# A change to a kernel

A Trainium2 kernel in Tile. Each change is traced through the code before it is run; then its result is given, and at the end why.

## The inputs

The reference program's inputs, by name, type and shape:

~~~text
x: float32 [8, 256, 32, 32]
L0_conv_ln_w: float32 [4, 256]
L0_conv_ln_b: float32 [4, 256]
L0_conv_in_proj_w: float32 [4, 1024, 256]
L0_conv_conv_w: float32 [4, 512, 4]
L0_conv_conv_b: float32 [4, 512]
L0_conv_x_proj_w: float32 [4, 48, 512]
L0_conv_dt_proj_w: float32 [4, 512, 16]
L0_conv_dt_proj_b: float32 [4, 512]
L0_conv_A_log: float32 [4, 512, 16]
L0_conv_D: float32 [4, 512]
L0_conv_out_proj_w: float32 [4, 256, 512]
L0_conv_se_w1: float32 [64, 256]
L0_conv_se_b1: float32 [64]
L0_conv_se_w2: float32 [256, 64]
L0_conv_se_b2: float32 [256]
L0_conv_bn_w: float32 [256]
L0_conv_bn_b: float32 [256]
L1_conv_w_proj: float32 [256, 768]
L1_conv_b_proj: float32 [768]
L1_conv_w_out: float32 [256, 256]
L1_conv_b_out: float32 [256]
L2_conv_Wq: float32 [256, 256]
L2_conv_bq: float32 [256]
L2_conv_Wk: float32 [256, 256]
L2_conv_bk: float32 [256]
L2_conv_Wv: float32 [256, 256]
L2_conv_bv: float32 [256]
L2_conv_gamma: float32 [1]
L3_conv_Wq: float32 [256, 256]
L3_conv_bq: float32 [256]
L3_conv_Wk: float32 [256, 256]
L3_conv_bk: float32 [256]
L3_conv_Wv: float32 [256, 256]
L3_conv_bv: float32 [256]
L3_conv_Wo: float32 [256, 256]
L3_conv_bo: float32 [256]
~~~

## The kernel

This version passes the check below. Parts that the changes do not touch are left out, as marked.

~~~python
import math
from contextlib import ExitStack
from itertools import chain
import numpy as np
import concourse.bass as bass
import concourse.tile as tile
from concourse import mybir
from concourse._compat import with_exitstack
from concourse.masks import make_identity
F32 = mybir.dt.float32
AF = mybir.ActivationFunctionType
ALU = mybir.AluOpType
AX = mybir.AxisListType
PSUM = bass.MemoryType.PSUM
DRAM = bass.MemoryType.DRAM
P = 128
B, C, HW = 8, 256, 1024
CT = C // P
T = 512
NCH = HW // T
NL, DI, DS, DTR, K = 4, 512, 16, 16, 4
DT = DI // P
NG = 2
TT = HW // P
H = P // 2
NB = T // P
NGR = DS // NG
X_B, X_C, XP = 32, 96, 112
V_CW, V_CB, V_DB, V_AL, V_D, V_LW, V_LB, V_N = 0, 16, 20, 24, 88, 92, 94, 96
G_SEB2, G_BNW, G_BNB, G_BQ1, G_BK1, G_BO1, G_BQ2, G_BK2, G_BQ3, G_BK3, G_BO3, G_N = range(0, 24, 2)
class InOrder:
    def __init__(self, tc, engine):
        self.tc, self.engine = tc, engine
    def __getattr__(self, name):
        def call(*args, **kwargs):
            return self.tc.keep_in_program_order(getattr(self.engine, name)(*args, **kwargs))
        return call
class Engines:
    def __init__(self, tc):
        nc = tc.nc
        self.tensor, self.vector, self.scalar, self.gpsimd = (InOrder(tc, e) for e in (nc.tensor, nc.vector, nc.scalar, nc.gpsimd))
        self.sync = nc.sync
LAG_Y = 3
PARTS = ("ct", "a", "bx0", "da0", "y", "z", "bx1", "da1", "b", "hc", "c", "d")
BESIDE_SCAN = (
    ("weights", 2, (0, 0, 0, 11)),
    ("onward", 1, (1, 8, 8, 8, 8, 13, 19, 25, 27, 31, 35, 35, 41, 45, 46, 51)),
    ("turn", 1, (46, 49, 57, 58)),
    ("outward", -1, (6, 13, 16, 20, 23, 30, 32, 33, 35, 41, 48, 50, 53, 53, 57)),
    ("inward", 2, (0, 0, 3, 10, 15, 19, 19, 29, 29, 34, 39, 39, 44, 44, 44, 46, 49, 59, 63)),
)
DIAGONALS = (12, 24, 36, 39, 44, 48, 52, 56)
LAST_ON_VECTOR = (2, 1)
PROLOGUE = "WIIWIZZZWIWWIIIIIIIIIIIIIIIJOJOJOGJOJJOGJOOOJOOJJJTGCOGOJOGCGOJJOOTJDGJJJGTJT"
def mamba_phase(tc, ctx, a, spill, ident, gvec, stats):
    nc = Engines(tc)
    cst = ctx.enter_context(tc.tile_pool(name="m_cst", bufs=1))
    wp = ctx.enter_context(tc.tile_pool(name="m_w", bufs=1))
    wk1 = ctx.enter_context(tc.tile_pool(name="m_wk1", bufs=1))
    wk2 = ctx.enter_context(tc.tile_pool(name="m_wk2", bufs=2))
    wk5 = ctx.enter_context(tc.tile_pool(name="m_wk5", bufs=5))
    wk3 = ctx.enter_context(tc.tile_pool(name="m_wk3", bufs=3))
    dgp = ctx.enter_context(tc.tile_pool(name="m_dg", bufs=NGR + 2))
    dap = ctx.enter_context(tc.tile_pool(name="m_da", bufs=8))
    drp = ctx.enter_context(tc.tile_pool(name="m_dr", bufs=3, space=DRAM))
    dr1 = ctx.enter_context(tc.tile_pool(name="m_dr1", bufs=1, space=DRAM))
    ps_b = ctx.enter_context(tc.tile_pool(name="m_psb", bufs=2, space=PSUM))
    ps_y = ctx.enter_context(tc.tile_pool(name="m_psy", bufs=1, space=PSUM))
    ps_m = ctx.enter_context(tc.tile_pool(name="m_psm", bufs=2, space=PSUM))
    mean_w = cst.tile([P, P], F32, name="mean_w")
    nc.gpsimd.memset(mean_w, 1.0 / C)
    eps = cst.tile([P, 1], F32, name="eps")
    nc.gpsimd.memset(eps, 1e-5)
    twin = cst.tile([P, H], F32, name="twin")
    for r in range(2):
        nc.vector.tensor_copy(twin[r * H:(r + 1) * H, :], ident[r * H:(r + 1) * H, r * H:(r + 1) * H])
    HALF = H * NB * H * NG
    diagonals = [dr1.tile([(NGR + 1) * 2 * HALF], F32, name=f"diagonals{k}") for k in range(2)]
    zero = wk1.tile([P, CT, T], F32, name="zero", tag="res")[:, 0, :]
    nc.gpsimd.memset(zero, 0.0)
    se1 = cst.tile([P, CT, 64], F32, name="se1")
    se2 = cst.tile([64, C], F32, name="se2")
    seb1 = cst.tile([64, 1], F32, name="seb1")
    seb2 = cst.tile([P, CT], F32, name="seb2")
    def clear():
        for d in diagonals:
            for g in range(NGR + 1):
                nc.sync.dma_start(d[g * 2 * HALF:(g + 1) * 2 * HALF].rearrange("(p r) -> p r", p=P), zero)
            yield
        nc.sync.dma_start(se1, a["se_w1"])
        nc.sync.dma_start(se2, a["se_w2"])
        nc.sync.dma_start(seb1, a["se_b1"])
        nc.scalar.activation(seb2, gvec[:, G_SEB2:G_SEB2 + CT], AF.Identity, scale=-1.0)
    def weights(s):
# ... lines 95 to 98 left out
        v = w["vec"] = wp.tile([P, V_N], F32, name=f"vec{l}", tag="vec", bufs=2)
        nc.sync.dma_start(v, a["m_vec"][l])
        w["in"] = wp.tile([P, CT, 2 * DI], F32, name=f"win{l}", tag="win")
        nc.sync.dma_start(w["in"], a["m_in"][l])
        yield
        w["A"] = wp.tile([P, DT * DS], F32, name=f"A{l}", tag="A", bufs=2)
# ... lines 105 to 107 left out
        w["dd"] = wp.tile([P, DT, H], F32, name=f"dd{l}", tag="dd", bufs=2)
        for j in range(DT):
            nc.gpsimd.tensor_scalar_mul(w["dd"][:, j, :], twin, v[:, V_D + j:V_D + j + 1])
        yield
        ps = ps_m.tile([P, T], F32, name=f"pib{l}", tag="mm")
# ... lines 113 to 116 left out
        w["ib"] = wp.tile([P, 2 * DT], F32, name=f"ib{l}", tag="ib")
        nc.scalar.copy(w["ib"], ps[:, :2 * DT])
        w["nb"] = wp.tile([P, DT], F32, name=f"nb{l}", tag="nb")
        nc.scalar.activation(w["nb"], w["ib"][:, :DT], AF.Identity, scale=-1.0)
        w["head"] = wp.tile([P, DT, K - 1], F32, name=f"head{l}", tag="head")
        w["cb"] = wp.tile([P, DT], F32, name=f"cb{l}", tag="cb")
        taps = v[:, V_CW:V_CW + DT * K].rearrange("p (j k) -> p k j", k=K)
        nc.gpsimd.tensor_tensor(w["head"][:, :, K - 2], taps[:, 0, :], w["nb"], ALU.mult)
        for k in range(1, K):
            nc.gpsimd.tensor_tensor(w["cb"], taps[:, 0, :] if k == 1 else w["cb"], taps[:, k, :], ALU.add)
            if k < K - 1:
                nc.gpsimd.tensor_tensor(w["head"][:, :, K - 2 - k], w["cb"], w["nb"], ALU.mult)
        nc.gpsimd.tensor_tensor(w["cb"], w["cb"], w["ib"][:, :DT], ALU.mult)
        nc.gpsimd.tensor_tensor(w["cb"], w["cb"], v[:, V_CB:V_CB + DT], ALU.add)
        yield
        for k in range(CT):
            nc.scalar.activation(w["in"][:, k, :], w["in"][:, k, :], AF.Identity, scale=v[:, V_LW + k:V_LW + k + 1])
    def x_weights(l, w):
        w["x"] = wp.tile([P, DT, XP], F32, name=f"wx{l}", tag="wx")
        nc.sync.dma_start(w["x"], a["m_x"][l])
    def dt_weights(l, w):
        w["dt"] = wp.tile([H + DTR, DI], F32, name=f"wdt{l}", tag="wdt")
        for r in range(2):
            nc.sync.dma_start(w["dt"][r * H:r * H + DTR, :], a["m_dt"][l])
    def out_weights(l, w):
        w["out"] = wp.tile([P, DT, C], F32, name=f"wo{l}", tag="wo")
        nc.sync.dma_start(w["out"], a["m_out"][l])
    def exp_ln_table():
        nc.scalar.preload_act_table_set("natural_log_exp_and_others")
    def tokens(t):
        return t.rearrange("p (b h t) -> p h b t", h=2, b=NB)
    def halves(t):
        return t.rearrange("p (h b t) -> p h b t", h=2, b=NB)
    def inward(s):
        l, u, b, c, st = s["l"], s["name"], s["b"], s["c"], s["st"]
# ... lines 152 to 156 left out
        pmu = ps_m.tile([P, T], F32, name=f"pmu{u}", tag="mm")
        for k in range(CT):
            nc.tensor.matmul(pmu, lhsT=mean_w, rhs=x[:, k, :], start=(k == 0), stop=(k == CT - 1))
        xn = wk1.tile([P, CT, T], F32, name=f"xn{u}", tag="xn")
        nc.vector.tensor_tensor(xn, x, pmu.unsqueeze(1).to_broadcast([P, CT, T]), ALU.subtract)
        yield
        sq = wk1.tile([P, CT, T], F32, name=f"sq{u}", tag="sq")
        nc.scalar.activation(sq, xn, AF.Square)
        yield
        pvar = ps_m.tile([P, T], F32, name=f"pvar{u}", tag="mm")
# ... lines 167 to 170 left out
        yield
        nc.vector.tensor_tensor(xn, xn, pvar.unsqueeze(1).to_broadcast([P, CT, T]), ALU.mult)
        yield
        def in_proj(e):
            ps = ps_m.tile([P, T], F32, name=f"pin{u}_{e}", tag="mm")
            for k in range(CT):
                nc.tensor.matmul(ps, lhsT=w["in"][:, k, e * P:(e + 1) * P], rhs=xn[:, k, :],
                                 start=(k == 0), stop=(k == CT - 1))
            return ps
        taps = w["vec"][:, V_CW:V_CW + DT * K].rearrange("p (j k) -> p j k", k=K)
        if c == 0:
            tail = st["tail"] = wk2.tile([P, DT, K - 1], F32, name=f"tail{u}", tag="tail")
            head = w["head"]
        else:
            tail = st["tail"]
            head = wk1.tile([P, DT, K - 1], F32, name=f"head{u}", tag="head")
            more = wk1.tile([P, DT, K - 1], F32, name=f"more{u}", tag="more")
            nc.gpsimd.tensor_tensor(head, tail, taps[:, :, 0:1].to_broadcast([P, DT, K - 1]), ALU.mult)
            for k in range(1, K - 1):
                n = K - 1 - k
                nc.gpsimd.tensor_tensor(more[:, :, :n], tail[:, :, k:], taps[:, :, k:k + 1].to_broadcast([P, DT, n]), ALU.mult)
                nc.gpsimd.tensor_tensor(head[:, :, :n], head[:, :, :n], more[:, :, :n], ALU.add)
        xin = s["xin"] = []
        for q in range(DT // 2):
            xin.append(wk5.tile([P, 2, T], F32, name=f"xin{u}_{q}", tag="xin"))
            for i in range(2):
                j = 2 * q + i
                ps = in_proj(j)
                nc.scalar.activation(xin[q][:, i, :], ps, AF.Identity, scale=taps[:, j, K - 1:K], bias=w["cb"][:, j:j + 1])
                if c == 0:
                    nc.scalar.copy(tail[:, j, :], ps[:, T - K + 1:])
                yield
                for k in range(K - 1):
                    n = K - 1 - k
                    nc.vector.scalar_tensor_tensor(xin[q][:, i, n:], ps[:, :T - n], taps[:, j, k:k + 1], xin[q][:, i, n:], ALU.mult, ALU.add)
                yield
            nc.gpsimd.tensor_tensor(xin[q][:, :, :K - 1], xin[q][:, :, :K - 1], head[:, 2 * q:2 * q + 2, :], ALU.add)
        sz = s["sz"] = wk3.tile([P, DT, T], F32, name=f"sz{u}", tag="sz")
        for e in range(DT):
# ... lines 210 to 212 left out
        for q in range(DT // 2):
            nc.scalar.activation(xin[q], xin[q], AF.Silu)
        nc.scalar.activation(sz, sz, AF.Silu)
        exp_ln_table()
        yield
        pp = ps_m.tile([P, T], F32, name=f"pp{u}", tag="mm")
        for i in range(DT):
            nc.tensor.matmul(pp[:XP, :], lhsT=w["x"][:, i, :], rhs=xin[i // 2][:, i % 2, :], start=(i == 0), stop=(i == DT - 1))
        proj = s["proj"] = wk1.tile([XP, T], F32, name=f"proj{u}", tag="proj")
        nc.scalar.copy(tokens(proj), halves(pp[:XP, :]))
        cd = s["cd"] = drp.tile([DS, T], F32, name=f"cdr{u}", tag="cdr")
        for h in range(2):
            nc.sync.dma_start(halves(cd)[:, h], tokens(proj[X_C:X_C + DS, :])[:, h])
        yield
    def onward(s):
        w, u, xin, proj = s["w"], s["name"], s["xin"], s["proj"]
        if "dt" not in w:
            dt_weights(s["l"], w)
        def col(i):
            return w["vec"][:, i:i + 1]
        pb = ps_m.tile([P, NB, DS], F32, name=f"pb{u}", tag="mm")
        for k in range(NB):
            nc.tensor.transpose(pb[:, k, :], proj[X_B:X_B + DS, k * P:(k + 1) * P], ident[X_B:X_B + DS, X_B:X_B + DS])
        bt = s["bt"] = wk1.tile([P, NB, DS], F32, name=f"bt{u}", tag="bt")
        nc.scalar.copy(bt, pb)
        scatter(s)
        yield
        s["dt"], s["dtx"], s["dtxT"], s["dg"] = [], [], [], []
        for q in range(DT // 2):
            dt = wk3.tile([P, 2, T], F32, name=f"dt{u}_{q}", tag="dt")
            s["dt"].append(dt)
            e = wk1.tile([P, 2, T], F32, name=f"e{u}_{q}", tag="e")
            pds = [ps_m.tile([P, T], F32, name=f"pd{u}_{q}_{r}", tag="mm") for r in range(2)]
            for r in range(2):
                i = 2 * q + r
                nc.tensor.matmul(pds[r], lhsT=w["dt"][r * H:r * H + DTR, i * P:(i + 1) * P], rhs=tokens(proj[r * H:r * H + DTR, :]),
                                 start=True, stop=True)
            for r in range(2):
                nc.scalar.activation(e[:, r, :], pds[r], AF.Abs, bias=col(V_DB + 2 * q + r))
# ... lines 252 to 254 left out
            one = wk1.tile([P, 2, T], F32, name=f"one{u}_{q}", tag="one")
            nc.scalar.activation(one, e, AF.Identity, bias=1.0)
            yield
            ln = wk1.tile([P, 2, T], F32, name=f"ln{u}_{q}", tag="sq")
# ... lines 259 to 267 left out
            dtx = wk1.tile([P, 2, T], F32, name=f"dtx{u}_{q}", tag="dtx")
            for i in range(2):
                nc.gpsimd.tensor_tensor(tokens(dtx[:, i, :]), halves(dt[:, i, :]), halves(xin[q][:, i, :]), ALU.mult)
            s["dtx"].append(dtx)
            yield
    def turn(s):
        u = s["name"]
        for q in range(DT // 2):
            dtxT = wk3.tile([P, 2, NB, P], F32, name=f"dtxT{u}_{q}", tag="dtxT")
            s["dtxT"].append(dtxT)
            for i in range(2):
                pt = ps_m.tile([P, NB, P], F32, name=f"pt{u}_{q}_{i}", tag="mm")
                for k in range(NB):
                    nc.tensor.transpose(pt[:, k, :], s["dtx"][q][:, i, k * P:(k + 1) * P], ident)
                nc.scalar.copy(dtxT[:, i, :, :], pt)
                yield
    def scatter(s):
        d = s["dgd"] = diagonals[s["n"] % len(diagonals)]
        for h in range(2):
            for k in range(NB):
                at = h * HALF + k * H * NG
                to = d[at:at + NGR * 2 * HALF].rearrange("(g r) -> g r", g=NGR)[:, :H * (NB * H * NG + NG)]
                to = to.rearrange("g (p r) -> p g r", p=H)[:, :, :NG]
                nc.sync.dma_start(to, s["bt"][h * H:(h + 1) * H, k, :].rearrange("p (g j) -> p g j", j=NG))
    def diagonal(s):
        g = len(s["dg"])
        dg = dgp.tile([P, NB, H, NG], F32, name=f"dg{s['name']}_{g}", tag="dg")
        nc.sync.dma_start(dg, s["dgd"][g * 2 * HALF:(g + 1) * 2 * HALF].rearrange("(p b t j) -> p b t j", p=P, b=NB, t=H))
        s["dg"].append(dg)
    def load_x(s, what):
        x = wk2.tile([P, CT, T], F32, name=f"{what}{s['name']}", tag="x")
        b, c = s["b"], s["c"]
        src = a["x"][b].rearrange("(k p) t -> p k t", p=P)[:, :, c * T:(c + 1) * T] if s["l"] == 0 else spill[b][c]
        nc.sync.dma_start(x, src)
        return x
    def outward(s):
# ... lines 304 to 307 left out
        def project(m, q):
            if q == 0:
                po[m] = ps_m.tile([P, T], F32, name=f"po{u}_{m}", tag="mm")
            for i in range(2 * q, 2 * q + 2):
                nc.tensor.matmul(po[m], lhsT=w["out"][:, i, m * P:(m + 1) * P], rhs=s["sz"][:, i, :],
                                 start=(i == 0), stop=(i == DT - 1))
        final = s is units[-1]
        for m in range(CT):
            if m not in po:
                project(m, 0)
            if final and m == 0:
                project(1, 0)
            if m == 0 or not final:
                yield
            project(m, 1)
            nc.vector.tensor_tensor(x[:, m, :], po[m], x[:, m, :], ALU.add)
            if m < CT - 1 and not final:
                yield
        gating = s["l"] == NL - 1
        if not (gating and c == NCH - 1):
            nc.sync.dma_start(spill[b][c], x)
        if not gating:
            return
        last = b == B - 1
        ys, rs = {}, {}
        def load_gated(h):
            y = ys[h] = x if h == c else wk2.tile([P, CT, T], F32, name=f"sx{b}_{h}", tag="x")
            if h != c:
                nc.sync.dma_start(y, spill[b][h])
            r = rs[h] = wk1.tile([P, CT, T], F32, name=f"res{b}_{h}", tag="xn" if last and h == c else "res")
            nc.sync.dma_start(r, a["x"][b].rearrange("(k p) t -> p k t", p=P)[:, :, h * T:(h + 1) * T])
            return y, r
        if last and c == NCH - 1:
            for h in range(NCH):
                load_gated(h)
        if c == 0:
            st["sm"] = wk2.tile([P, NCH, CT], F32, name=f"sm{b}", tag="sm")
# ... lines 345 to 348 left out
        p1 = ps_m.tile([P, T], F32, name=f"se1_{b}", tag="mm")
# ... lines 350 to 352 left out
        g1 = wk2.tile([64, 1], F32, name=f"g1_{b}", tag="g1")
        nc.scalar.activation(g1, p1[:64, 0:1], AF.Relu, scale=1.0 / HW, bias=seb1)
        yield
        p2 = ps_m.tile([P, T], F32, name=f"se2_{b}", tag="mm")
        for m in range(CT):
            nc.tensor.matmul(p2[:, m:m + 1], lhsT=se2[:, m * P:(m + 1) * P], rhs=g1, start=True, stop=True)
        g2 = wk2.tile([P, CT], F32, name=f"g2_{b}", tag="g2")
        for m in range(CT):
# ... lines 361 to 364 left out
        for h in range(NCH):
            if not last:
                yield from gated(b, h, g2, *load_gated(h))
        if last:
            yield
            for h in range(NCH):
                for m in range(CT):
                    if h == c:
                        nc.vector.scalar_tensor_tensor(ys[h][:, m, :], ys[h][:, m, :], g2[:, m:m + 1], rs[h][:, m, :], ALU.mult, ALU.add)
                    else:
                        nc.scalar.activation(ys[h][:, m, :], ys[h][:, m, :], AF.Identity, scale=g2[:, m:m + 1])
                if h != c:
# ... lines 377 to 382 left out
    def gated(b, h, g2, y, r):
        yield
        for m in range(CT):
            nc.scalar.activation(y[:, m, :], y[:, m, :], AF.Identity, scale=g2[:, m:m + 1])
        yield
        nc.gpsimd.tensor_tensor(y, y, r, ALU.add)
        yield
        for m in range(CT):
            nc.vector.bn_stats(stats[:, m, (b * NCH + h) * 6:(b * NCH + h + 1) * 6], y[:, m, :])
        nc.sync.dma_start(spill[b][h], y)
        yield
    def forced(s, q, g, i):
        bx = ps_b.tile([P, T, NG], F32, name=f"bx{s['name']}_{q}_{g}_{i}", tag="bx")
        for k in range(NB):
            for h in range(2):
                for r in range(2):
                    t = h * (T // 2) + k * H
                    nc.tensor.matmul(bx[r * H:(r + 1) * H, t:t + H, :], lhsT=s["dtxT"][q][h * H:(h + 1) * H, i, k, r * H:(r + 1) * H],
                                     rhs=s["dg"][g][h * H:(h + 1) * H, k, :, :], start=True, stop=True)
        return bx
    def decays(s, q, g, i):
        das = []
        for j in range(NG):
            da = dap.tile([P, T], F32, name=f"da{s['name']}_{q}_{g}_{i}_{j}", tag="da")
            nn = (2 * q + i) * DS + NG * g + j
            nc.scalar.activation(da, s["dt"][q][:, i, :], AF.Exp, scale=s["w"]["A"][:, nn:nn + 1])
            das.append(da)
        return das
    def summed(s, q, g, j, h):
        if g == 0 and j == 0:
            s["y"] = [ps_y.tile([P, T], F32, name=f"y{s['name']}_{q}_{r}", tag=f"y{r}") for r in range(2)]
            for r in range(2):
                for i in range(2):
                    nc.tensor.matmul(s["y"][r][i * H:(i + 1) * H, :], lhsT=s["w"]["dd"][r * H:(r + 1) * H, 2 * q + i, :],
                                     rhs=s["xin"][q][r * H:(r + 1) * H, i, :], start=True, stop=False)
        for r in range(2):
            for i in range(2):
                nc.tensor.matmul(s["y"][r][i * H:(i + 1) * H, :], lhsT=twin[r * H:(r + 1) * H, :], rhs=h[r * H:(r + 1) * H, i, j, :],
                                 start=False, stop=(g == NGR - 1 and j == NG - 1))
    def gate(s, q):
        for r in range(2):
            z = s["sz"][:, 2 * q + r, :]
            nc.vector.tensor_tensor(z, s["y"][r], z, ALU.mult)
    units = []
    for l in range(NL):
        for b in range(B):
            st = {}
            for c in range(NCH):
                units.append({"l": l, "b": b, "c": c, "st": st, "n": len(units), "name": f"{l}_{b}_{c}", "last": (b, c) == (B - 1, NCH - 1)})
    steps = [(s, q, g) for s in units for q in range(DT // 2) for g in range(NGR)]
    per_unit = len(steps) // len(units)
    das, cts, hs = {}, {}, {}
    def broadcast(i):
        s, q, g = steps[i]
        ct = cts[i] = wk3.tile([P, NG, T], F32, name=f"ct{s['name']}_{q}_{g}", tag="ct")
        nc.sync.dma_start(ct, s["cd"][NG * g:NG * (g + 1), :].partition_broadcast(P))
    def decay(i, k):
        das[i, k] = decays(*steps[i], k)
    def state(i, k, bx):
        s, q, g = steps[i]
        if k == 0:
            hs[i] = wk3.tile([P, 2, NG, T], F32, name=f"h{s['name']}_{q}_{g}", tag="h", bufs=4)
        c, st = s["c"], s["st"]
        if c == 0 and "h" not in st:
            st["h"] = wk2.tile([P, DT // 2, NGR, 2, NG], F32, name=f"hc{s['name']}", tag="hc")
        for j in range(NG):
            init = 0.0 if c == 0 else st["h"][:, q, g, k, j:j + 1]
            nc.vector.tensor_tensor_scan(hs[i][:, k, j, :], das[i, k][j], bx[:, :, j], init, ALU.mult, ALU.add)
    def product(i):
        s, q, g = steps[i]
        h = hs[i]
        if s["c"] < NCH - 1:
            nc.vector.tensor_reduce(s["st"]["h"][:, q, g, :, :], h[:, :, :, T - 1:T], AX.X, ALU.add)
        multiply = nc.vector.tensor_tensor if len(steps) - i in LAST_ON_VECTOR else nc.gpsimd.tensor_tensor
        multiply(h, h, cts.pop(i).unsqueeze(1).to_broadcast([P, 2, NG, T]), ALU.mult)
    layers = {}
    stages = {"weights": weights, "inward": inward, "onward": onward, "turn": turn, "outward": outward}
    side, early = {}, {}
    def beside(n, slot):
        for what, d, when in BESIDE_SCAN:
            if not 0 <= n + d < len(units) or slot not in when:
                continue
            s = units[n + d]
            if n == len(units) and slot < 4 * LAG_Y:
                continue
            if what not in side:
# ... lines 469 to 471 left out
            if slot == when[-1]:
                for _ in side.pop(what):
                    pass
                if what == "turn" and "out" not in s["w"]:
                    out_weights(s["l"], s["w"])
        if slot in DIAGONALS and 0 <= n + 1 < len(units):
            diagonal(units[n + 1])
    stages_first = {"W": weights(units[0]), "I": inward(units[0]), "Z": clear(), "J": inward(units[1]), "O": onward(units[0]), "T": turn(units[0])}
    for what in PROLOGUE:
        if what == "G":
            diagonal(units[0])
        elif what == "C":
            broadcast(len(cts))
        elif what == "D":
            for k in range(2):
                decay(0, k)
        else:
            next(stages_first[what], None)
    for stage in stages_first.values():
        for _ in stage:
            pass
    out_weights(units[0]["l"], units[0]["w"])
    for i in range(len(steps) + per_unit):
        if i == len(steps) - 2:
            early["outward"] = outward(units[-1])
            for _ in range(2):
                next(early["outward"])
        n, at = divmod(i, per_unit)
        for part in PARTS:
            if part in "abcd":
                beside(n, 4 * at + "abcd".index(part))
            elif part == "ct":
                if 0 <= i + 2 < len(steps):
                    broadcast(i + 2)
            elif part[:2] == "da":
                if 0 <= i + 1 < len(steps):
                    decay(i + 1, int(part[2]))
            elif part[:2] == "bx":
                if 0 <= i < len(steps):
                    k = int(part[2])
                    state(i, k, forced(*steps[i], k))
            elif part == "hc":
                if 0 <= i < len(steps):
                    product(i)
            elif 0 <= i - LAG_Y < len(steps):
                s, q, g = steps[i - LAG_Y]
                if part == "y":
                    for j in range(NG):
                        summed(s, q, g, j, hs[i - LAG_Y])
                    del hs[i - LAG_Y]
                elif g == NGR - 1:
                    gate(s, q)
ATT_W = ("wq1", "wk1", "wv1", "wo1", "wq2", "wk2", "wv2", "wq3", "wk3", "wv3", "wo3")
def bn_scale(nc, cst, gvec, stats):
    eps = cst.tile([P, 1], F32, name="eps2")
    nc.gpsimd.memset(eps, 1e-5)
    mv = cst.tile([P, CT, 2], F32, name="mv")
    bsc = cst.tile([P, CT], F32, name="bsc")
    for m in range(CT):
        nc.vector.bn_aggr(mv[:, m, :], stats[:, m, :])
    nc.scalar.activation(bsc, mv[:, :, 1], AF.Ln, bias=eps)
    nc.scalar.activation(bsc, bsc, AF.Exp, scale=-0.5)
    nc.vector.tensor_tensor(bsc, bsc, gvec[:, G_BNW:G_BNW + CT], ALU.mult)
    return mv, bsc
LAG = {1: 1, 2: 1}
PARTS_H = {
# ... lines 538 to 540 left out
BESIDE_H = {
# ... lines 542 to 560 left out
    ),
    "last": (
        ("end", (20, 22, 22, 46)),
    ),
}
def attention_phase(tc, ctx, a, spill, ident, gvec, stats, out, top):
    nc = Engines(tc)
    cst = ctx.enter_context(tc.tile_pool(name="f_cst", bufs=1))
    xp = ctx.enter_context(tc.tile_pool(name="f_x", bufs=4))
    qp = ctx.enter_context(tc.tile_pool(name="f_q", bufs=3))
    kp = ctx.enter_context(tc.tile_pool(name="f_k", bufs=2))
    pp = ctx.enter_context(tc.tile_pool(name="f_p", bufs=10))
    zp = ctx.enter_context(tc.tile_pool(name="f_z", bufs=3))
    sp = ctx.enter_context(tc.tile_pool(name="f_s", bufs=2))
    ps_s = ctx.enter_context(tc.tile_pool(name="f_pss", bufs=2, space=PSUM))
    ps_o = ctx.enter_context(tc.tile_pool(name="f_pso", bufs=4, space=PSUM))
    def load(name, shape, src):
        t = cst.tile(shape, F32, name=name)
        nc.sync.dma_start(t, src)
        return t
    xs = {}
    def load_x(b):
        x = xs[b] = xp.tile([P, CT, HW], F32, name=f"fx{b}", tag="x")
        for h in range(NCH):
            nc.sync.dma_start(x[:, :, h * T:(h + 1) * T], spill[b][h])
    load_x(0)
    w = {k: load(k, [P, CT, C], a[k]) for k in ("wq1", "wk1", "wv1")}
    bv = {1: load("bv1", [P, C], a["bv1"].partition_broadcast(P))}
    ones = cst.tile([P, P], F32, name="ones")
    nc.gpsimd.memset(ones, 1.0)
    least = cst.tile([P, T], F32, name="least")
    nc.gpsimd.memset(least, 1.0)
    most = cst.tile([P, T], F32, name="most")
    nc.gpsimd.memset(most, 1.0)
    shift = cst.tile([P, 1], F32, name="shift")
    nc.gpsimd.memset(shift, -40.0)
    mv, bsc = bn_scale(nc, cst, gvec, stats)
    nmu = cst.tile([P, CT], F32, name="nmu")
    nc.scalar.activation(nmu, mv[:, :, 0], AF.Identity, scale=-1.0)
    def gcol(i):
        return gvec[:, i:i + 1]
    def extremes(z):
        nc.vector.tensor_tensor(least, z, least, ALU.min)
        nc.vector.tensor_tensor(most, z, most, ALU.max)
    def project(name, wt, m, x, half):
        ps = ps_o.tile([P, T], F32, name=name, tag="o")
        for k in range(CT):
            nc.tensor.matmul(ps, lhsT=wt[:, k, m * P:(m + 1) * P], rhs=x[:, k, half * T:(half + 1) * T],
                             start=(k == 0), stop=(k == CT - 1))
        return ps
    def qkv(n, b, x, bq, bk, s):
        u = f"{n}_{b}"
        q = s["q"] = qp.tile([P, CT, HW], F32, name=f"fq{u}", tag="q")
        k = s["k"] = kp.tile([P, CT, HW], F32, name=f"fk{u}", tag="k") if bk is not None else None
        v = s["v"] = qp.tile([P, TT, C], F32, name=f"fv{u}", tag="v")
        for m in range(CT):
# ... lines 617 to 625 left out
            for t in range(0, TT, 2):
                ps = ps_o.tile([P, 2, C], F32, name=f"fwv{u}_{t}", tag="o")
# ... lines 628 to 633 left out
    def heads(n, b, s, D, scale):
# ... lines 635 to 637 left out
        steps = [(m, half, kt) for m in range(CT) for half in range(2) for kt in range(TT)]
        probs, acc, summed = {}, {}, []
        def weights(i):
            m, half, kt = steps[i]
            scs = [ps_s.tile([P, 2, T], F32, name=f"fs{u}_{i}_{j}", tag="s") for j in range(pairs)]
            for h in range(2 * pairs):
                r = h * D
                nc.tensor.matmul(scs[h // 2][:, h % 2, :], lhsT=k[r:r + D, m, kt * P:(kt + 1) * P], rhs=q[r:r + D, m, half * T:(half + 1) * T],
                                 start=True, stop=True)
            ps = probs[i] = []
            for j in range(pairs):
                p = pp.tile([P, 2, T], F32, name=f"fp{u}_{i}_{j}", tag="p")
                nc.scalar.activation(p, scs[j], AF.Exp, scale=scale)
                ps.append(p)
        def product(i):
            m, half, kt = steps[i]
            if kt == 0:
                acc[m, half] = ps_o.tile([P, T], F32, name=f"fo{u}_{m}_{half}", tag="o")
            if kt == 1:
                acc[m, half, "z"] = [zp.tile([P, 2, T], F32, name=f"fz{u}_{m}_{half}_{j}", tag="z") for j in range(pairs)]
            ps = probs[i]
            for h in range(2 * pairs):
                r = h * D
                nc.tensor.matmul(acc[m, half][r:r + D, :], lhsT=v[:, kt, m * P + r:m * P + r + D], rhs=ps[h // 2][:, h % 2, :],
                                 start=(kt == 0), stop=(kt == TT - 1))
            if kt:
                for j in range(pairs):
                    add = nc.gpsimd.tensor_tensor if j else nc.vector.tensor_tensor
                    add(acc[m, half, "z"][j], acc[m, half, "z"][j] if kt > 1 else probs[i - 1][j], ps[j], ALU.add)
                del probs[i - 1]
            if kt == TT - 1:
                del probs[i]
                summed.append((m, half))
        def divide(m, half):
            z = ps_o.tile([P, T], F32, name=f"fzs{u}_{m}_{half}", tag="o")
            for h in range(2 * pairs):
                r = h * D
                nc.tensor.matmul(z[r:r + D, :], lhsT=ones[:, :D], rhs=acc[m, half, "z"][h // 2][:, h % 2, :], start=True, stop=True)
            rec = sp.tile([P, T], F32, name=f"frec{u}_{m}_{half}", tag="rec")
            nc.vector.reciprocal(rec, z)
            nc.vector.tensor_tensor(q[:, m, half * T:(half + 1) * T], acc.pop((m, half)), rec, ALU.mult)
            extremes(z)
        lag = LAG[pairs]
        for i in range(0, len(steps) + lag + 2, 2):
            for part in PARTS_H[pairs]:
                if part[:2] == "fs":
                    if i + int(part[2]) < len(steps):
                        weights(i + int(part[2]))
                elif part[:2] == "fo":
                    if lag <= i + int(part[2]) < len(steps) + lag:
                        product(i + int(part[2]) - lag)
                elif part == "z":
                    for g in summed:
                        divide(*g)
                    summed.clear()
                else:
                    yield 3 * i + int(part)
    def residual(b, x, s):
        for m in range(CT):
            for half in range(2):
                sl = slice(half * T, (half + 1) * T)
                ps = project(f"fpo1_{b}_{m}_{half}", w["wo1"], m, s["q"], half)
                nc.vector.scalar_tensor_tensor(x[:, m, sl], ps, gcol(G_BO1 + m), x[:, m, sl], ALU.add, ALU.add)
                yield
    def output(b, s):
        for m in range(CT):
            for half in range(2):
                sl = slice(half * T, (half + 1) * T)
                ps = project(f"fpo3_{b}_{m}_{half}", w["wo3"], m, s["q"], half)
                y = sp.tile([P, T], F32, name=f"fy3_{b}_{m}_{half}", tag="y")
                nc.vector.tensor_scalar(y, ps, gcol(G_BO3 + m), None, ALU.add)
                nc.sync.dma_start(out[b, m * P:(m + 1) * P, sl], y)
                yield
    def layer2(b, x):
# ... lines 712 to 714 left out
        steps = [(half, a) for half in range(2) for a in range(TT // 2)]
        probs, acc = {}, {}
        def weights(half, a):
            sc = ps_s.tile([P, 2, T], F32, name=f"fs2{b}_{half}_{a}", tag="s")
            for j in range(2):
                t = 2 * a + j
                for m in range(CT):
                    nc.tensor.matmul(sc[:, j, :], lhsT=x[:, m, t * P:(t + 1) * P], rhs=q[:, m, half * T:(half + 1) * T],
                                     start=(m == 0), stop=(m == CT - 1))
            p = probs[half, a] = pp.tile([P, 2, T], F32, name=f"fp2{b}_{half}_{a}", tag="p")
            nc.scalar.activation(p, sc, AF.Exp, bias=shift, scale=-1.0)
            yield
        def product(half, a):
            if a == 0:
                acc["o"] = [ps_o.tile([P, T], F32, name=f"fo2{b}_{half}_{m}", tag="o") for m in range(CT)]
            p = probs[half, a]
            for m in range(CT):
                for j in range(2):
                    nc.tensor.matmul(acc["o"][m], lhsT=v[:, 2 * a + j, m * P:(m + 1) * P], rhs=p[:, j, :],
                                     start=(a == 0 and j == 0), stop=(a == TT // 2 - 1 and j == 1))
                if m == 0:
                    yield
            if a == 1:
                acc["z"] = zp.tile([P, 2, T], F32, name=f"fz2{b}_{half}", tag="z2", bufs=2)
            if a:
                nc.gpsimd.tensor_tensor(acc["z"], acc["z"] if a > 1 else probs[half, 0], p, ALU.add)
                probs.pop((half, a - 1))
            if a == TT // 2 - 1:
                nc.gpsimd.tensor_tensor(acc["z"][:, 0, :], acc["z"][:, 0, :], acc["z"][:, 1, :], ALU.add)
            yield
        def divide(half):
            z = ps_o.tile([P, T], F32, name=f"fzs2{b}_{half}", tag="o")
            nc.tensor.matmul(z, lhsT=ones, rhs=acc["z"][:, 0, :], start=True, stop=True)
            rec = sp.tile([P, T], F32, name=f"fr2{b}_{half}", tag="rec")
            nc.vector.reciprocal(rec, z)
            sl = slice(half * T, (half + 1) * T)
            for m in range(CT):
                nc.vector.tensor_tensor(q[:, m, sl], acc["o"][m], rec, ALU.mult)
            extremes(z)
            nc.gpsimd.tensor_tensor(q[:, :, sl], q[:, :, sl], x[:, :, sl], ALU.add)
            acc.clear()
            del probs[half, TT // 2 - 1]
            yield
        for i in range(len(steps) + 1):
            if i < len(steps):
                yield from weights(*steps[i])
            if i:
# ... lines 762 to 766 left out
    def begin(b, s):
# ... lines 768 to 770 left out
        for m in range(CT):
            if b == 0 and m:
                nc.vector.tensor_scalar(x[:, m, :], x[:, m, :], nmu[:, m:m + 1], bsc[:, m:m + 1], ALU.add, ALU.mult)
                nc.vector.tensor_scalar(x[:, m, :], x[:, m, :], gcol(G_BNB + m), None, ALU.add)
                continue
# ... lines 776 to 780 left out
    for b in range(B):
        order += [(1, b + 1)] if b + 1 < B else []
        order += [(3, b)]
    state = {o: {} for o in order}
    def end(i):
        if i:
            n, b = order[i - 1]
            if n == 1:
                yield from residual(b, xs[b], state[1, b])
                yield from layer2(b, xs[b])
            else:
                yield from output(b, state[3, b])
    def begins(i):
        if i + 1 < len(order):
            n, b = order[i + 1]
            if n == 1:
                yield from begin(b, state[1, b])
            else:
                yield from qkv(3, b, xs[b], gvec[:, G_BQ3:G_BQ3 + CT], gvec[:, G_BK3:G_BK3 + CT], state[3, b])
    start = begin(0, state[1, 0])
    for _ in range(5):
        next(start)
    w.update({k: load(k, [P, CT, C], a[k]) for k in ATT_W if k not in ("wq2", "wk2") and k not in w})
    pe = load("pe", [P, CT, HW], a["pe"])
    bv.update({n: load(f"bv{n}", [P, C], a[f"bv{n}"].partition_broadcast(P)) for n in (2, 3)})
    gamma = load("gamma", [P, 1], a["gamma"].partition_broadcast(P))
    rows = [load(k, [P, CT, C], a[k]) for k in ("wq2_rows", "wk2_rows")]
    w["wq2"] = cst.tile([P, CT, C], F32, name="wqk2")
    bias2 = cst.tile([P, CT], F32, name="bias2")
    def weights2():
        nc.scalar.activation(w["wv2"], w["wv2"], AF.Identity, scale=gamma)
        nc.scalar.activation(bv[2], bv[2], AF.Identity, scale=gamma)
        for m in range(CT):
            ps = ps_o.tile([P, T], F32, name=f"wqk2_{m}", tag="o")
# ... lines 815 to 818 left out
            ps = ps_o.tile([P, T], F32, name=f"bias2_{m}", tag="o")
# ... lines 820 to 824 left out
    for i, (n, b) in enumerate(order):
        D = 64 if n == 1 else 32
        ends, nexts = end(i) if i else chain(start, weights2()), begins(i)
        kind = {0: "first", 1: "second", len(order) - 2: "late", len(order) - 1: "last"}.get(i, n)
        rest = {"end": ends, "begin": nexts}
        for slot in heads(n, b, state[n, b], D, D ** -0.5):
# ... lines 831 to 833 left out
        for _ in chain(ends, nexts):
            pass
    for _ in output(B - 1, state[3, B - 1]):
        pass
    ends = cst.tile([P, 2], F32, name="ends")
# ... lines 839 to 842 left out
    low = cst.tile([P, 1], F32, name="low")
    nc.vector.tensor_tensor(low, ends[:, 0:1], ends[:, 1:2], ALU.mult)
    ps = ps_o.tile([P, T], F32, name="fcount", tag="o")
    nc.tensor.matmul(ps[0:1, 0:1], lhsT=low, rhs=ones[:, 0:1], start=True, stop=True)
    nc.vector.tensor_scalar(top, ps[0:1, 0:1], P - 0.5, None, ALU.is_lt)
def general_attention(tc, ctx, a, spill, ident, gvec, stats, out):
    nc = tc.nc
    xp = ctx.enter_context(tc.tile_pool(name="a_x", bufs=2))
    cst = ctx.enter_context(tc.tile_pool(name="a_cst", bufs=1))
    qp = ctx.enter_context(tc.tile_pool(name="a_q", bufs=1))
    pp = ctx.enter_context(tc.tile_pool(name="a_p", bufs=3))
    tp = ctx.enter_context(tc.tile_pool(name="a_t", bufs=2))
    sp = ctx.enter_context(tc.tile_pool(name="a_s", bufs=2))
    ps_s = ctx.enter_context(tc.tile_pool(name="a_pss", bufs=2, space=PSUM))
    ps_t = ctx.enter_context(tc.tile_pool(name="a_pst", bufs=2, space=PSUM))
    ps_o = ctx.enter_context(tc.tile_pool(name="a_pso", bufs=2, space=PSUM))
    def load(name, shape, src):
        t = cst.tile(shape, F32, name=name)
        nc.sync.dma_start(t, src)
        return t
# ... lines 863 to 866 left out
    ones = cst.tile([P, P], F32, name="g_ones")
    nc.gpsimd.memset(ones, 1.0)
    mv, bsc = bn_scale(nc, cst, gvec, stats)
    def gcol(i):
        return gvec[:, i:i + 1]
    def project(name, wt, m, x, half):
        ps = ps_o.tile([P, T], F32, name=name, tag="o")
        for k in range(CT):
            nc.tensor.matmul(ps, lhsT=wt[:, k, m * P:(m + 1) * P], rhs=x[:, k, half * T:(half + 1) * T],
                             start=(k == 0), stop=(k == CT - 1))
        return ps
    def attention(n, b, x, gq, gk, heads, scale, op, finish):
        u = f"{n}_{b}"
        D = C // heads
        q = qp.tile([P, CT, HW], F32, name=f"q{u}", tag="q")
        k = qp.tile([P, CT, HW], F32, name=f"k{u}", tag="k")
        for m in range(CT):
            for half in range(2):
                sl = slice(half * T, (half + 1) * T)
                ps = project(f"pq{u}_{m}_{half}", w[f"wq{n}"], m, x, half)
                nc.vector.tensor_scalar(q[:, m, sl], ps, gcol(gq + m), scale, ALU.add, ALU.mult)
                ps = project(f"pk{u}_{m}_{half}", w[f"wk{n}"], m, x, half)
                nc.scalar.activation(k[:, m, sl], ps, AF.Identity, bias=gcol(gk + m))
        va = qp.tile([P, TT, heads, 2 * D if 2 * D <= P else D], F32, name=f"va{u}", tag="va")
        if 2 * D <= P:
            nc.gpsimd.memset(va[:, :, :, D:], 1.0)
        for t in range(TT):
            ps = ps_o.tile([P, T], F32, name=f"pv{u}_{t}", tag="o")
# ... lines 895 to 899 left out
        def operands(h):
            if D > P:
                return [(q[:, m, :], k[:, m, :]) for m in range(CT)]
            r = h * D % P
            return [(q[r:r + D, h * D // P, :], k[r:r + D, h * D // P, :])]
        def weights(h, t):
            s = ps_s.tile([P, HW], F32, name=f"s{u}_{h}_{t}", tag="s")
            qk = operands(h)
            for half in range(2):
                for j, (qj, kj) in enumerate(qk):
                    nc.tensor.matmul(s[:, half * T:(half + 1) * T], lhsT=qj[:, t * P:(t + 1) * P],
                                     rhs=kj[:, half * T:(half + 1) * T], start=(j == 0), stop=(j == len(qk) - 1))
            e = sp.tile([P, 1], F32, name=f"e{u}_{h}_{t}", tag="e", bufs=4)
            nc.vector.tensor_reduce(e, s, AX.X, op, negate=(op == ALU.max))
            p = pp.tile([P, HW], F32, name=f"p{u}_{h}_{t}", tag="p")
            nc.scalar.activation(p, s, AF.Exp, bias=e, scale=1.0 if op == ALU.max else -1.0)
            return p
        def turn(h, t, p, pt):
            for g in range(2):
                ps = ps_t.tile([P, TT // 2, P], F32, name=f"t{u}_{h}_{t}_{g}", tag="t")
                for j in range(TT // 2):
                    kt = g * TT // 2 + j
                    nc.tensor.transpose(ps[:, j, :], p[:, kt * P:(kt + 1) * P], ident)
                qc = t % (TT // 2) * P
                copy = nc.scalar.copy if g else nc.vector.tensor_copy
                copy(pt[:, g * TT // 2:(g + 1) * TT // 2, qc:qc + P], ps)
        def product(h, half, pt):
            def accumulate(name, rows, lhsT):
                o = ps_o.tile([P, T], F32, name=name, tag="o")
                for kt in range(TT):
                    nc.tensor.matmul(o[:rows, :], lhsT=lhsT(kt), rhs=pt[:, kt, :], start=(kt == 0), stop=(kt == TT - 1))
                return o
            name = f"o{u}_{h}_{half}"
            if 2 * D <= P:
                o = accumulate(name, 2 * D, lambda kt: va[:, kt, h, :])
                finish(h, half, [o[:D, :]], o[D:2 * D, :])
            else:
                sums = accumulate(name, P, lambda kt: ones)
                finish(h, half, [accumulate(f"{name}_{m}", P, lambda kt: va[:, kt, 0, m * P:(m + 1) * P]) for m in range(CT)], sums)
        steps = [(h, t) for h in range(heads) for t in range(TT)]
        ps_, pts = {}, {}
        for i in range(len(steps) + 2):
            if i < len(steps):
                ps_[i] = weights(*steps[i])
            if 0 <= i - 1 < len(steps):
                h, t = steps[i - 1]
                half = t // (TT // 2)
                if t % (TT // 2) == 0:
                    pts[h, half] = tp.tile([P, TT, T], F32, name=f"pt{u}_{h}_{half}", tag="pt")
# ... lines 949 to 954 left out
    def normalized(n, b, heads, res):
        D = C // heads
        def finish(h, half, os, sums):
            sl = slice(half * T, (half + 1) * T)
            rec = sp.tile([D, T], F32, name=f"rec{n}_{b}_{h}_{half}", tag="rec")
            nc.vector.reciprocal(rec, sums)
            r = h * D % P
            nc.vector.tensor_tensor(res[r:r + D, h * D // P, sl], os[0], rec, ALU.mult)
        return finish
    def layer1(b, x):
        res = qp.tile([P, CT, HW], F32, name=f"res1_{b}", tag="res")
        attention(1, b, x, G_BQ1, G_BK1, 4, 64 ** -0.5, ALU.max, normalized(1, b, 4, res))
        for m in range(CT):
            for half in range(2):
                sl = slice(half * T, (half + 1) * T)
                ps = project(f"po1_{b}_{m}_{half}", w["wo1"], m, res, half)
                nc.vector.scalar_tensor_tensor(x[:, m, sl], ps, gcol(G_BO1 + m), x[:, m, sl], ALU.add, ALU.add)
    def layer2(b, x):
        def finish(h, half, os, sums):
            sl = slice(half * T, (half + 1) * T)
            rec = sp.tile([P, T], F32, name=f"rec2_{b}_{half}", tag="rec")
            nc.vector.reciprocal(rec, sums)
            for m in range(CT):
                t = sp.tile([P, T], F32, name=f"t2_{b}_{half}_{m}", tag="t")
                nc.vector.tensor_tensor(t, os[m], rec, ALU.mult)
                nc.vector.scalar_tensor_tensor(x[:, m, sl], t, gamma, x[:, m, sl], ALU.mult, ALU.add)
        attention(2, b, x, G_BQ2, G_BK2, 1, 1.0, ALU.min, finish)
    def layer3(b, x):
        nc.gpsimd.tensor_tensor(x, x, pe, ALU.add)
        res = qp.tile([P, CT, HW], F32, name=f"res3_{b}", tag="res")
        attention(3, b, x, G_BQ3, G_BK3, 8, 32 ** -0.5, ALU.max, normalized(3, b, 8, res))
        for m in range(CT):
            for half in range(2):
                sl = slice(half * T, (half + 1) * T)
                ps = project(f"po3_{b}_{m}_{half}", w["wo3"], m, res, half)
                y = sp.tile([P, T], F32, name=f"y3_{b}_{m}_{half}", tag="t")
                nc.scalar.activation(y, ps, AF.Identity, bias=gcol(G_BO3 + m))
                nc.sync.dma_start(out[b, m * P:(m + 1) * P, sl], y)
    for b in range(B):
        x = xp.tile([P, CT, HW], F32, name=f"gx{b}", tag="x")
# ... lines 995 to 1003 left out
def tile_kernel(ctx: ExitStack, tc: tile.TileContext, a, out):
    nc = tc.nc
    top = ctx.enter_context(tc.tile_pool(name="top", bufs=1))
    ident = top.tile([P, P], F32, name="ident")
    make_identity(nc, ident)
    gvec = top.tile([P, G_N], F32, name="gvec")
    nc.sync.dma_start(gvec, a["g_vec"])
    stats = top.tile([P, CT, B * NCH * 6], F32, name="stats")
    flag = top.tile([1, 1], mybir.dt.int32, name="flag")
    dr = ctx.enter_context(tc.tile_pool(name="spill", bufs=1, space=DRAM))
    spill = [[dr.tile([P, CT, T], F32, name=f"spill{b}_{c}") for c in range(NCH)] for b in range(B)]
# ... lines 1015 to 1022 left out
def position_encoding():
    c, h, w = C, 32, 32
    d = c // 2
    div = np.exp(np.arange(0.0, d, 2, dtype=np.float32) * np.float32(-(math.log(10000.0) / d)))
    pw = np.arange(w, dtype=np.float32)[:, None] * div
    ph = np.arange(h, dtype=np.float32)[:, None] * div
    pe = np.zeros((c, h, w), np.float32)
    pe[0:d:2] = np.sin(pw).T[:, None, :]
    pe[1:d:2] = np.cos(pw).T[:, None, :]
    pe[d::2] = np.sin(ph).T[:, :, None]
    pe[d + 1::2] = np.cos(ph).T[:, :, None]
    return pe.reshape(CT, P, HW).transpose(1, 0, 2)
# ... lines 1035 to 1037 left out
    def lhs(w):
        *lead, o, n = w.shape
        w = w.reshape(*lead, o, n // P, P)
        return np.moveaxis(w, (-1, -2, -3), (-3, -2, -1))
    def vec(v):
        return np.moveaxis(v.reshape(*v.shape[:-1], -1, P), -1, -2)
    def tiles(w):
        L, n, k = w.shape
        return w.reshape(L, n // P, P, k).transpose(0, 2, 1, 3).reshape(L, P, -1)
# ... lines 1047 to 1050 left out
    for at, n in ((0, 0), (X_B, DTR), (H, 0), (X_C, DTR + DS)):
# ... lines 1052 to 1083 left out
def kernel(**inputs):
    import concourse.bacc as bacc
    from concourse.bass_utils import run_bass_kernel_spmd
    nc = bacc.Bacc("TRN2", target_bir_lowering=False, num_devices=1)
    arrays = {f"in_{k}": np.ascontiguousarray(v) for k, v in layout(inputs).items()}
    a = {k[3:]: nc.dram_tensor(k, v.shape, F32, kind="ExternalInput").ap() for k, v in arrays.items()}
    out = nc.dram_tensor("out", (B, C, HW), F32, kind="ExternalOutput").ap()
    with tile.TileContext(nc) as tc:
        tile_kernel(tc, a, out)
    r = run_bass_kernel_spmd(nc, [arrays], core_ids=[0])
    return r.results[0]["out"].reshape(B, C, 32, 32)
~~~

## The check

Each version is built for the chip and then run in the instruction-level simulator with its race detector on. The run must end, and the outputs must be finite and agree with the reference within bounds. A version can fail by a data race, a semaphore race, a deadlock, NaN or inf, wrong values, a read of memory that it has not written, or a refusal by the build. The simulator fills memory that was never written with NaN and refuses most reads of bytes that still belong to an earlier tile. Tile gives a tile its slot at its first write; tiles of one tag take their slots in the order in which the code first writes them, while other ready work may be reordered; a deadlock over slots is found when the kernel is built. The race detector takes semaphore waits and drains, with what follows from them, as order. Queue order serves between TensorE's matmuls and transposes, except in the row-tile case below; on another engine it does not order a compute instruction's write after an earlier compute instruction's read, whatever the distance. It also counts as data races, when nothing orders them, two engines on one PSUM bank and 32-partition quadrant, reads included; two matmuls from different row tiles of one tiling mode into one bank and quadrant; and two Pool instructions in which different Q7 cores both read or both write the same 16 partitions, the cores being counted from each operand's start partition. A wait on an engine's compute instruction covers its earlier compute instructions. Most reads of SBUF or PSUM bytes last written under another tensor's name are refused, padding included.

## Change 1, to the kernel above

~~~diff
--- before.py
+++ after.py
@@ -41,7 +41,7 @@
         self.tensor, self.vector, self.scalar, self.gpsimd = (InOrder(tc, e) for e in (nc.tensor, nc.vector, nc.scalar, nc.gpsimd))
         self.sync = nc.sync
 LAG_Y = 3
-PARTS = ("ct", "a", "bx0", "da0", "y", "z", "bx1", "da1", "b", "hc", "c", "d")
+PARTS = ("ct", "a", "bx0", "da0", "y", "z", "bx1", "da1", "b", "hc", "c", "g", "d")
 BESIDE_SCAN = (
     ("weights", 2, (0, 0, 0, 11)),
     ("onward", 1, (1, 8, 8, 8, 8, 13, 19, 25, 27, 31, 35, 35, 41, 45, 46, 51)),
@@ -410,19 +410,30 @@
         return das
     def summed(s, q, g, j, h):
         if g == 0 and j == 0:
-            s["y"] = [ps_y.tile([P, T], F32, name=f"y{s['name']}_{q}_{r}", tag=f"y{r}") for r in range(2)]
-            for r in range(2):
+            s["y"] = [ps_y.tile([P, NB, 2, H], F32, name=f"y{s['name']}_{q}_{r}", tag=f"y{r}") for r in range(2)]
+            for k in range(NB):
                 for i in range(2):
-                    nc.tensor.matmul(s["y"][r][i * H:(i + 1) * H, :], lhsT=s["w"]["dd"][r * H:(r + 1) * H, 2 * q + i, :],
-                                     rhs=s["xin"][q][r * H:(r + 1) * H, i, :], start=True, stop=False)
+                    for r in range(2):
+                        nc.tensor.matmul(s["y"][r][:, k, i, :], lhsT=s["xin"][q][r * H:(r + 1) * H, i, k * P:(k + 1) * P],
+                                         rhs=s["w"]["dd"][r * H:(r + 1) * H, 2 * q + i, :],
+                                         start=(k == 0 and i == 0), stop=False, skip_group_check=True)
+        last = g == NGR - 1 and j == NG - 1
+        for k in range(NB):
+            for i in range(2):
+                for r in range(2):
+                    nc.tensor.matmul(s["y"][r][:, k, i, :], lhsT=h[r * H:(r + 1) * H, i, j, k * P:(k + 1) * P], rhs=twin[r * H:(r + 1) * H, :],
+                                     is_transpose=True, start=False, stop=(last and k == NB - 1 and i == 1), skip_group_check=True)
+    def leave(s, q):
+        s["yt"] = wk1.tile([P, 2, NB, P], F32, name=f"yt{s['name']}_{q}", tag="res")
         for r in range(2):
-            for i in range(2):
-                nc.tensor.matmul(s["y"][r][i * H:(i + 1) * H, :], lhsT=twin[r * H:(r + 1) * H, :], rhs=h[r * H:(r + 1) * H, i, j, :],
-                                 start=False, stop=(g == NGR - 1 and j == NG - 1))
+            nc.scalar.copy(s["yt"][:, r, :, :].rearrange("p b t -> p (b t)"), s["y"][r].rearrange("p b i t -> p (b i t)"))
     def gate(s, q):
         for r in range(2):
             z = s["sz"][:, 2 * q + r, :]
-            nc.vector.tensor_tensor(z, s["y"][r], z, ALU.mult)
+            back = ps_m.tile([P, NB, P], F32, name=f"back{s['name']}_{q}_{r}", tag="mm")
+            for k in range(NB):
+                nc.tensor.transpose(back[:, k, :], s["yt"][:, r, k, :], ident)
+            nc.vector.tensor_tensor(z, back.rearrange("p b t -> p (b t)"), z, ALU.mult)
     units = []
     for l in range(NL):
         for b in range(B):
@@ -513,6 +524,9 @@
             elif part == "hc":
                 if 0 <= i < len(steps):
                     product(i)
+            elif part == "g":
+                if 0 <= i - LAG_Y - 1 < len(steps) and steps[i - LAG_Y - 1][2] == NGR - 1:
+                    gate(*steps[i - LAG_Y - 1][:2])
             elif 0 <= i - LAG_Y < len(steps):
                 s, q, g = steps[i - LAG_Y]
                 if part == "y":
@@ -520,7 +534,7 @@
                         summed(s, q, g, j, hs[i - LAG_Y])
                     del hs[i - LAG_Y]
                 elif g == NGR - 1:
-                    gate(s, q)
+                    leave(s, q)
 ATT_W = ("wq1", "wk1", "wv1", "wo1", "wq2", "wk2", "wv2", "wq3", "wk3", "wv3", "wo3")
 def bn_scale(nc, cst, gvec, stats):
     eps = cst.tile([P, 1], F32, name="eps2")
~~~

### Trace

1. The diff, hunk by hunk.
 - `PARTS` gains "g" between "c" and "d".
 - `summed`: the y tiles become `[P, NB, 2, H]` (512 fp32, one bank, tags y0/y1), tokens on partitions. The D term becomes 64-row matmuls with `start=(k == 0 and i == 0)`. The states are added by `is_transpose=True, start=False`.
 - New `leave`: ScalarE copies y into `yt`, pool `wk1`, tag "res", one slot.
 - `gate`: allocates two `back` tiles, tag "mm" of `ps_m` (two banks), 4 transposes each, then the VectorE product into `sz`.
 - Loop: "g" calls `gate` for step i-4; "z" calls `leave` for step i-3.

2. Are the layout and operands right? Old `y[r]` held channel half r of tile 2q+i on partitions i*64... New `y[r][t, k, i, c]` is `xin[r*64.., i, k*128+t]` times `dd`, so transposing block k back gives partition i*64+c, token k*128+t. That is the same layout, and `sz[:, 2*q+r, :]` matches. `lhsT` is [64,128], `rhs` [64,64], out [128,64]; both operands start at partition r*64. All are fp32. Shapes close.

3. Does the accumulation hold? The first matmul in each bank has k=0, i=0 and covers 128 partitions, so its clear covers the bank in all four quadrants. The other seven (k,i) blocks use disjoint columns, meet clear bits and overwrite. Then 16 rounds of transposes add. The Trainium skill's PSUM page says that 1- and 2-byte transposes never add, and that an fp32 transpose sets its bits; it does not state outright that an fp32 transpose adds. These are fp32, so that warning does not condemn them. Row half 0 writes only y0 and row half 1 only y1, so no bank is shared by two row tiles. Banks: bx 2x2, y 2, mm 2, total 8, unchanged.

4. When do the new parts run? There are 16 steps per unit, and slots are 4*at + 0..3 for a..d. `leave` runs at i-3 = 7 or 15 mod 16, so at=10 and at=2, after slots 40 and 8. `gate` runs at at=11 after slot 46 and at=3 after slot 14, before slot 15. So the second-half gate of unit n-1 moved from just after slot 8 to between slots 14 and 15 of unit n.

5. Tag "res": `yt` is 2*4*128*4 = 4096 bytes, equal to [P,2,512] fp32, so no growth. It lives in 8.5–14.5 and 40.5–46.5. The other writers are `zero` in the prologue and `load_gated` in the last layer. A `res` DMA issued between 40.5 and 46.5 would wait for the transposes at 46.5, which need nothing from that load. A `res` still live at 40.5 delays the ScalarE copy until the Pool add. Part of the surrounding lines is left out; the printed ones show no cycle here.

6. Does `outward` still read gated `sz`? Lines 304 to 307 are left out. Printed evidence: `early["outward"]` is advanced by `for _ in range(2): next(...)` at i = len(steps)-2, when the second half of the last unit is not gated even in the passing code. If the first advance already reached `project(0,0)`, the second would run `project(m, 1)` on ungated data. So one advance precedes the projections. For an ordinary unit: slot 6 preliminaries, slot 13 `project(0,0)`, slot 16 `project(0,1)`. Slot 16 follows gate at 14.5, so ordinary units are correct.

7. Final unit: two advances are already spent, and `if n == len(units) and slot < 4 * LAG_Y: continue` skips slot 6. The next advance is slot 13, part "b" of at=3. It runs `project(0,1)` and, with `final` suppressing the yields, `project(1,1)`. `gate(units[-1], 1)` comes in part "g" of the same step, later. These matmuls therefore read `sz` before y is multiplied in, provided that left-out lines 469–471 hand over `early`, as their use suggests. That would give wrong finite values in batch 7, second half, if the kernel gets that far.

8. Does tag "mm" have a free bank when `gate` asks? `ps_m` has two. At slot 13 `po[0]` is first written by `project(0,0)` and is read only at slot 16, by `nc.vector.tensor_tensor(x[:, m, :], po[m], ...)`. One bank is held at 14.5 in every unit n from 1 up.

9. What does `inward` hold then? `pvar` is written in one chunk and read after a `yield` by `nc.vector.tensor_tensor(xn, xn, pvar...)`. Printed yields: xn, sq, pvar, xn product (4); 2 for each of four tiles (8); after Silu; at the end. That is 14, plus a presumable one for each of four e passes whose body is left out: 18. The schedule lists 19 slots, and the prologue gives "I" about as many turns, which fits one further yield among left-out lines 152–156. Then the slots are: 0 load, 0 pmu, 3 sq, 10 pvar, 15 xn product. The tap pairs fall at 19/19, 29/29, 34/39 and 39/44. Under this mapping `pvar` is held from slot 10 to slot 15.

10. Follow it at n=1, at=3. Bank one holds `pvar` of unit 3, whose last reader is the VectorE product at slot 15. Bank two holds `po[0]` of unit 0, whose last reader is the VectorE add at slot 16. At 14.5 `back` for r=0 needs a bank. Its transposes on TensorE wait for one of those VectorE readers. On VectorE, `nc.vector.tensor_tensor(z, back...)` comes earlier in the code than both, and `Engines` wraps vector in `keep_in_program_order`. So that product waits for `back`, `back` waits for a bank, and the bank waits for a VectorE instruction behind that product. The add at slot 16 also waits for `project(0,1)`, behind `back` on TensorE and needing the gated `sz`. That is a cycle, unless `pvar` was read at slot 10 instead.

11. Does the gate at 46.5 meet the same? The tap pair closes at slot 44, the e passes appear self-contained, and `outward` holds no mm tile between 41 and 48 as far as the printed lines show. It closes.

12. Weighing: the layout and accumulation hold. Two faults stem from gating one step later: a slot cycle on "mm" at the first unit that has an outward beside it, found at build, and a stale `sz` read in the final unit. The cycle is met first and rests on one unseen yield, supported by the slot count; if that yield is absent, wrong values remain. The forecast is a deadlock.

Verdict before the run: it deadlocks (chance of passing: 6 in 100).

### Result

The version deadlocked.

~~~text
DeadlockException: Deadlock detected!
Tile win1_22581 (needed by I-22582, InstDMACopy from kernel.py::102) is waiting for a slot of tag 'win' of pool 'm_w' (bufs=1); all of that tag's slots are held by win0_139.
Tile wx1_22591 (needed by I-22592, InstDMACopy from kernel.py::136) is waiting for a slot of tag 'wx' of pool 'm_w' (bufs=1); all of that tag's slots are held by wx0_141.
Tile wdt1_24306 (needed by I-24307, InstDMACopy from kernel.py::140) is waiting for a slot of tag 'wdt' of pool 'm_w' (bufs=1); all of that tag's slots are held by wdt0_291.
Tile wo1_25704 (needed by I-25705, InstDMACopy from kernel.py::143) is waiting for a slot of tag 'wo' of pool 'm_w' (bufs=1); all of that tag's slots are held by wo0_490.
Tile vec2_48015 (needed by I-48016, InstDMACopy from kernel.py::100) is waiting for a slot of tag 'vec' of pool 'm_w' (bufs=2); all of that tag's slots are held by vec0_137, vec1_22579.
Tile xo0_0_1_3730 (needed by I-3731, InstDMACopy from kernel.py::301) is waiting for a slot of tag 'x' of pool 'm_wk2' (bufs=2); all of that tag's slots are held by x0_2_0_3541, xo0_0_0_2148.
Tile dg0_1_0_2_2849 (needed by I-2850, InstDMACopy from kernel.py::295) is waiting for a slot of tag 'dg' of pool 'm_dg' (bufs=10); all of that tag's slots are held by dg0_0_1_0_694, dg0_0_1_1_976, dg0_0_1_2_1262, dg0_0_1_3_1353, dg0_0_1_4_1457, dg0_0_1_5_1587, dg0_0_1_6_1682, dg0_0_1_7_1767, dg0_1_0_0_2259, dg0_1_0_1_2568.
Tile back0_0_0_1_0_2363 (needed by I-2364, InstMatmult from kernel.py::36) is waiting for a slot of tag 'mm' of pool 'm_psm' (bufs=2); all of that tag's slots are held by po0_0_0_0_2359, pvar0_1_1_2252.
Tile ct0_0_1_0_7_2477 (needed by I-2478, InstDMACopy from kernel.py::449) is waiting for a slot of tag 'ct' of pool 'm_wk3' (bufs=3); all of that tag's slots are held by ct0_0_1_0_4_2150, ct0_0_1_0_5_2257, ct0_0_1_0_6_2376.
If the tiles on a line above must be live at the same time, raise bufs= for their tag or give some of them another tag.
[cut]
~~~

## Trying a fix

Step 10 found it: back0_0_0_1_0 waits for tag 'mm', held by po0_0_0_0 and pvar0_1_1. Step 7's stale read remains behind it. Gating in `leave`'s step, into the bank `leave` empties, cures both and avoids `early`'s two po tiles.

~~~diff
--- before.py
+++ after.py
@@ -431,5 +431,5 @@
         for r in range(2):
             z = s["sz"][:, 2 * q + r, :]
-            back = ps_m.tile([P, NB, P], F32, name=f"back{s['name']}_{q}_{r}", tag="mm")
+            back = ps_y.tile([P, NB, P], F32, name=f"back{s['name']}_{q}_{r}", tag=f"y{r}")
             for k in range(NB):
                 nc.tensor.transpose(back[:, k, :], s["yt"][:, r, k, :], ident)
@@ -526,6 +526,6 @@
                     product(i)
             elif part == "g":
-                if 0 <= i - LAG_Y - 1 < len(steps) and steps[i - LAG_Y - 1][2] == NGR - 1:
-                    gate(*steps[i - LAG_Y - 1][:2])
+                if 0 <= i - LAG_Y < len(steps) and steps[i - LAG_Y][2] == NGR - 1:
+                    gate(*steps[i - LAG_Y][:2])
             elif 0 <= i - LAG_Y < len(steps):
                 s, q, g = steps[i - LAG_Y]
~~~

`back` now waits only for the ScalarE copy of y, and the next y waits for the VectorE product, issued a step earlier. Both gates precede the projections at slots 13 and 16. PSUM stays at eight banks. In the last layer `yt` likely waits for the Pool add at slot 41, whose scaling is already issued. What remains unproved is the adding fp32 transpose, which the deadlock hid. A pass is likely. Chance of passing: 80 in 100.

The patched version passed the check.

The run confirms the two edits together, not on a chip, and neither was tested alone. The patch cures the cycle. It gives up the step between `leave` and `gate`, and y now shares its bank with `back`. The stale `sz` read and `early`'s two po tiles rest on left-out lines; no run showed either, nor the wait for slot 41.

## Why change 1 failed

The rule comes from `bufs=2` and `keep_in_program_order`: a tile cannot get a slot while the last readers of all the slots of its tag stand behind the tile's own reader on an engine kept in program order.

Before the change, gate read `s["y"][r]` directly and took no "mm" tile. Tag `y{r}` restores that independence, because `leave`'s ScalarE copy, which precedes gate, frees the bank.

On a chip. The build stops while the instructions are being ordered, so no program exists and nothing reaches a chip.

The trace in hindsight. The forecast was right, and by the real cause. Steps 8 to 10 decided it and hold. Step 9 rested on one yield guessed among left-out lines; the message settles that `pvar` was still held when `back` asked. Step 7, the final unit reading `sz` before its second-half gate, relied on the left-out hand-over of `early`; the failing version stopped at build, so no run showed that read. Step 11, the gate after slot 46, also leans on left-out lines and is not settled. Step 3's fp32 transpose accumulation stays in the patched version, which passes the check.

To carry over. When a change adds a tile to a shared tag, list which tiles hold that tag's slots at that point of the interleaved schedule, and check that at least one slot is free or becomes free without waiting for the new tile's own instructions or for anything behind them on an engine kept in program order.
